# A change to a kernel

A Trainium2 kernel in raw Bass. Each change is traced through the code before it is run; then its result is given, and at the end why.

## The inputs

The reference program's inputs, by name, type and shape:

~~~text
x: float32 [2, 1024, 256]
ctx_1024: float32 [2, 154, 256]
g_xattn: float32 [4]
g_ffn: float32 [4]
L0_xattn_Wq: float32 [256, 256]
L0_xattn_Wk: float32 [256, 256]
L0_xattn_Wv: float32 [256, 256]
L0_xattn_gru_wih: float32 [768, 256]
L0_xattn_gru_whh: float32 [768, 256]
L0_xattn_gru_bih: float32 [768]
L0_xattn_gru_bhh: float32 [768]
L0_xattn_slot_norm_w: float32 [256]
L0_xattn_input_norm_w: float32 [256]
L0_ffn_packed_weight: int32 [16384]
L0_ffn_weight_scale: float32 [1]
L0_ffn_bias: float32 [256]
L1_xattn_wq: float32 [256, 256]
L1_xattn_bq: float32 [256]
L1_xattn_wk: float32 [256, 256]
L1_xattn_bk: float32 [256]
L1_xattn_wv: float32 [256, 256]
L1_xattn_bv: float32 [256]
L1_xattn_wo: float32 [256, 256]
L1_xattn_bo: float32 [256]
L1_ffn_weight: float32 [256, 256]
L1_ffn_aux_weight1: float32 [256, 256]
L1_ffn_aux_weight2: float32 [256, 256]
L1_ffn_bias: float32 [256]
L2_xattn_Wq: float32 [256, 256]
L2_xattn_bq: float32 [256]
L2_xattn_Wk: float32 [256, 256]
L2_xattn_bk: float32 [256]
L2_xattn_Wv: float32 [256, 256]
L2_xattn_bv: float32 [256]
L2_xattn_Wo: float32 [256, 256]
L2_xattn_bo: float32 [256]
L2_ffn_Wr: float32 [8, 256]
L2_ffn_br: float32 [8]
L2_ffn_W1: float32 [8, 1024, 256]
L2_ffn_b1: float32 [8, 1024]
L2_ffn_W2: float32 [8, 256, 1024]
L2_ffn_b2: float32 [8, 256]
L3_xattn_Wq: float32 [256, 256]
L3_xattn_bq: float32 [256]
L3_xattn_Wk: float32 [256, 256]
L3_xattn_bk: float32 [256]
L3_xattn_Wv: float32 [256, 256]
L3_xattn_bv: float32 [256]
L3_ffn_router_w: float32 [32, 256]
L3_ffn_router_bias: float32 [32]
L3_ffn_gate_w: float32 [32, 128, 256]
L3_ffn_up_w: float32 [32, 128, 256]
L3_ffn_down_w: float32 [32, 256, 128]
L3_ffn_sgate_w: float32 [512, 256]
L3_ffn_sup_w: float32 [512, 256]
L3_ffn_sdown_w: float32 [256, 512]
~~~

## The kernel

This version passes the check below. Parts that the changes do not touch are left out, as marked.

~~~python
from contextlib import ExitStack
import concourse.bass as bass
from concourse import mybir
F32 = mybir.dt.float32
BF16 = mybir.dt.bfloat16
I32 = mybir.dt.int32
U32 = mybir.dt.uint32
ALU = mybir.AluOpType
ACT = mybir.ActivationFunctionType
AX = mybir.AxisListType
P = 128
B, S, D, M = 2, 1024, 256, 154
C = D // P
T = B * S // P
GT = 4
GN = GT * P
G = T // GT
GB = G // B
MR = M - P
BM = B * M
# ... lines 21 to 29 left out
LN_EPS, RMS_EPS = 1e-5, 1e-6
RSQRT_MAGIC = 0x5F3759DF
NEWTON = 3
class Chain:
    def __init__(self, eng, sem, per_turn=0, turn=0):
        self.eng, self.sem, self.n = eng, sem, 0
        self.base, self.per_turn = turn * per_turn, per_turn
    def step(self, ins):
        ins.then_inc(self.sem, 1)
        self.n += 1
    def settle(self, n=None):
        self.eng.wait_ge(self.sem, self.base + (self.n if n is None else n))
# ... lines 42 to 45 left out
        self.sem, self.base, n = sem, {}, 0
# ... lines 47 to 60 left out
def build(nc, d, out, last_stage):
    ctx = ExitStack()
    with ctx:
        def sb(name, shape, dt=F32):
            return ctx.enter_context(nc.sbuf_tensor(name, shape, dt))
        def sem(name):
            return ctx.enter_context(nc.semaphore(name))
# ... lines 68 to 70 left out
        bank = [psum[:, i] for i in range(8)]
        x_tok = sb("x_tok", [P, T, D])
        ident = sb("ident", [P, P])
        ones = sb("ones", [P, P])
        ctxT = sb("ctxT", [P, C, BM])
        tanh_g = sb("tanh_g", [P, 8])
        arena = sb("arena", [P, 32768])
# ... lines 78 to 83 left out
            return arena[:, at:at + cols]
        xn = sb("xn", [P, G, GT, D])
        xq = sb("xq", [P, 2, GT * D], BF16)
        xnT = sb("xnT", [P, 2, C, GN])
        stats = sb("stats", [P, 2, GT, 6])
        meanvar = sb("meanvar", [P, 2, GT, 2])
        add_row = sb("add_row", [P, 5, D])
        ident_bf = sb("ident_bf", [P, P], BF16)
        scrap = sb("scrap", [P, 64])
        scraps = iter(range(64))
        def take_wait(dve):
            k = next(scraps)
            dve.memset(scrap[:, k:k + 1], 0.0)
        nwt = sb("nwt", [P, 2, 3, T])
        hT = carve(C * T * P).rearrange("p (c n) -> p c n", c=C)
        wqkv0 = carve(3 * C * D).rearrange("p (w c n) -> p w c n", w=3, c=C)
        wih = carve(C * 3 * D).rearrange("p (c n) -> p c n", c=C)
        whh = carve(C * 3 * D).rearrange("p (c n) -> p c n", c=C)
        vec0 = carve(16 * C).rearrange("p (v c) -> p v c", c=C)
        sq = carve(2 * C * GN).rearrange("p (q c n) -> p q c n", q=2, c=C)
        PnT = carve(C * BM).rearrange("p (c n) -> p c n", c=C)
        kvT = carve(2 * C * BM).rearrange("p (w c n) -> p w c n", w=2, c=C)
        kqT = carve(C * BM).rearrange("p (c n) -> p c n", c=C)
        vW = carve(B * 3 * D).rearrange("p (b n) -> p b n", b=B)
        vWr = carve(B * 3 * D).rearrange("p (b n) -> p b n", b=B)
# ... lines 109 to 114 stand in the diff
        gate_r = carve(2 * GN).rearrange("p (q n) -> p q n", q=2)
        gate_z = carve(2 * GN).rearrange("p (q n) -> p q n", q=2)
        gate_u = carve(2 * GN).rearrange("p (q n) -> p q n", q=2)
        cand = carve(2 * GN).rearrange("p (q n) -> p q n", q=2)
        small = carve(256)
        rms16 = small[:, 0:T]
        mx = small[:, 16:32].rearrange("p (k b q) -> p k b q", k=2, b=B)[:, :, :, 0:2]
# ... lines 122 to 128 stand in the diff
        unpacked = sb("unpacked", [P, C, D // 4], I32)
        tern = sb("tern", [P, C, D], BF16)
        qT = xnT[:].bitcast(BF16)
        wscale = sb("wscale", [P, 1])
        amax = sb("amax", [P, G, 3, GT])
        used[0] = 0
        wmha = carve(2 * 4 * C * D).rearrange("p (l w c n) -> p l w c n", l=2, w=4, c=C)
        vmha = carve(2 * 4 * C).rearrange("p (l v c) -> p l v c", l=2, v=4)
        qhT = carve(2 * C * GN).rearrange("p (u c n) -> p u c n", u=2, c=C)
        keys = carve(C * B * 2 * M).rearrange("p (c b h m) -> p c b h m", c=C, b=B, h=2)
        ctxR = carve(C * B * P).rearrange("p (c b n) -> p c b n", c=C, b=B)
        vals = carve(B * H * P + P)
        valsR = carve(B * 4 * P + P)
        probs = carve(2 * H * M).rearrange("p (u h m) -> p u h m", u=2, h=H)
        probsR = carve(2 * H * 32).rearrange("p (u h m) -> p u h m", u=2, h=H)
        probsT = carve(2 * 20 * P).rearrange("p (u h m) -> p u h m", u=2, h=20)
        headsT = carve(2 * C * GN).rearrange("p (u c n) -> p u c n", u=2, c=C)
        smax = carve(2 * H).rearrange("p (u h) -> p u h", u=2)
        nmax = carve(2 * H).rearrange("p (u h) -> p u h", u=2)
        hsum = carve(2 * H).rearrange("p (u h) -> p u h", u=2)
        rsum = carve(2 * H).rearrange("p (u h) -> p u h", u=2)
        bvrow = carve(C * P).rearrange("p (c n) -> p c n", c=C)
        mask16 = sb("mask16", [P, 2])
        mask32 = sb("mask32", [P, 4])
# ... lines 153 to 177 left out
        vals6 = carve(B * D).rearrange("p (b n) -> p b n", b=B)
        vals6R = carve(B * D).rearrange("p (b n) -> p b n", b=B)
        sc6 = carve(2 * GT * M).rearrange("p (u t m) -> p u t m", u=2, t=GT)
        probs6T = carve(2 * GN).rearrange("p (u n) -> p u n", u=2)
        probs6R = carve(2 * GN).rearrange("p (u n) -> p u n", u=2)
# ... lines 183 to 195 left out
        hshared = arena[:, 30720:30720 + 2048].rearrange("p (h n) -> p h n", n=GN)
# ... lines 197 to 204 left out
        before = sb("before", [P, P], BF16)
# ... lines 206 to 211 left out
        for s_, E_, K_, NT_, region in ((5, E2, 1, NT2, xq[:].rearrange("p u n -> p (u n)").bitcast(F32)),
# ... lines 213 to 218 left out
            route[s_] = dict(
                E=E_, K=K_, NT=NT_,
# ... lines 221 to 241 left out
        def head_steps():
            for n in range(-1, T + 1):
# ... lines 244 to 257 left out
                yield n, ops
# ... lines 259 to 292 left out
        vals_ready = series("vals_ready", {l: B for l in range(2)})
# ... lines 294 to 328 left out
            sem(k) for k in ("scored6", "scores_read6", "max_ready6", "exp_ready6", "turned6", "main_copied6",
                             "rest_copied6", "pv_done6"))
        consts_made = sem("consts_made")
        gains_ready = sem("gains_ready")
        dve_step = sem("dve_step")
        xn_ready = Alternate(series("xn_ready_even", {s: G for s in (0, 2, 4, 6)}), series("xn_ready_odd", {s: G for s in (1, 3, 5, 7)}))
        turned = series("turned", {s: G * C for s in (0, 1, 3, 5, 6, 7)})
        xnT_ready = series("xnT_ready", {s: G * C for s in (0, 1, 3, 5, 6, 7)})
        h_ready = sem("h_ready")
        c_sq = sem("c_sq")
        c_ms = sem("c_ms")
        c_rms = sem("c_rms")
        c_pn = sem("c_pn")
        c_kv = sem("c_kv")
        c_kv_copied = sem("c_kv_copied")
        c_kq = sem("c_kq")
        c_kq_copied = sem("c_kq_copied")
        c_vw = sem("c_vw")
        c_vw_copied = sem("c_vw_copied")
        sq_ready = sem("sq_ready")
        ms_ready = sem("ms_ready")
        diag_ready = sem("diag_ready")
        spread_ready = sem("spread_ready")
        spread_copied = sem("spread_copied")
# ... lines 353 to 363 stand in the diff
        cand_ready = sem("cand_ready")
        slotsT_ready = sem("slotsT_ready")
        x_done = Alternate(series("x_done_even", {s: G for s in (0, 2, 4, 6)}), series("x_done_odd", {s: G for s in (1, 3, 5, 7)}))
        xs5 = nc.dram_tensor("xs5", (NT2 * P, D), F32, kind="Internal").ap()
        ys5 = nc.dram_tensor("ys5", (NT2 * P, D), F32, kind="Internal").ap()
        xs7 = nc.dram_tensor("xs7", (NT4 * P, D), F32, kind="Internal").ap()
        ys7 = nc.dram_tensor("ys7", (NT4 * P, D), F32, kind="Internal").ap()
        block = ctx.enter_context(nc.Block())
        def route_constants_gpsimd(pool):
            pool.memset(zeros[:], 0.0).then_inc(route_consts, 1)
            pool.memset(ones_bf[:], 1.0).then_inc(route_consts, 1)
            pool.iota(iota_e[:], [[1, 32]], base=0, channel_multiplier=0,
                      allow_small_or_imprecise_dtypes=True).then_inc(route_consts, 1)
            pool.iota(iota_n[:], [[1, 96]], base=0, channel_multiplier=0,
                      allow_small_or_imprecise_dtypes=True).then_inc(route_consts, 1)
            pool.wait_ge(route_consts, 2)
            pool.affine_select(before[:], ones_bf[:], [[1, P]], ALU.is_gt, 0.0, base=0,
                               channel_multiplier=-1).then_inc(route_consts, 1)
            pool.affine_select(upto[:, 0], ones_bf[:, 0:32], [[1, 32]], ALU.is_gt, 0.0, base=0,
                               channel_multiplier=-1).then_inc(route_consts, 1)
            pool.affine_select(upto[:, 1], ones_bf[:, 0:32], [[1, 32]], ALU.is_ge, 0.0, base=0,
                               channel_multiplier=-1).then_inc(route_consts, 1)
        def place(s, g):
            if s == 7 and g == 2:
                return xnT_more
            return xnT_last if s == 7 and g == 3 else xnT[:, g % 2]
        def route_tensor(pe, s, wr, wr_loaded, free):
            r = route[s]
            E = r["E"]
# ... lines 393 to 407 left out
            for n in range(T):
                dst = bank[4][:, n * E:(n + 1) * E]
                ins = pe.matmul(dst, before[:], r["any_hot"][:, n], start=True, stop=(n == 0))
                if n:
                    ins = pe.matmul(dst, ones_bf[:], r["earlier"][:, n], start=False, stop=True)
# ... lines 413 to 428 left out
        def route_vector(dve, ch, s, br):
            r = route[s]
            E, K, NT = r["E"], r["K"], r["NT"]
            dve.wait_ge(route_consts, 7)
            for g in range(G):
# ... lines 434 to 452 left out
                with nc.allow_low_precision(reason="sums of zeros and ones"):
# ... lines 454 to 470 left out
            dve.tensor_scalar(r["tiles_b"][0:E], ones[0:E], r["count"][0:E, 0:1], None, ALU.mult).then_inc(tiles_ready.sem, 1)
# ... lines 472 to 506 left out
        def shares_vector(dve, ch):
# ... lines 508 to 515 left out
            ch.step(dve.reciprocal(total[:, 0:T], total[:, 0:T]))
# ... lines 517 to 584 left out
            def step(q, u, first=False):
                sp.wait_ge(*in_turned.at(7, 2 * (q + 1)))
                load(q + 2, u)
                if not first:
                    sp.wait_ge(*out_ready.at(7, q))
                    store(q - 1, 1 - u)
# ... lines 591 to 631 left out
            def step(q, u, turn, first=False):
                now, ahead = experts_of(q), experts_of(q + 1)
                hidden(q + 1, 1 - u, ahead)
                turn_in(u, turn)
                output(q, u, now, first)
                turn_hidden(q + 1, 1 - u)
# ... lines 638 to 735 left out
            def step(q, u, first=False):
                sp.wait_ge(*in_turned.at(5, q + 1))
                load(q + 2, u)
                if not first:
                    sp.wait_ge(*out_ready.at(5, q))
                    store(q - 1, 1 - u)
# ... lines 742 to 783 left out
            def step(i, u, turn):
                now, ahead = expert_of(i), expert_of(i + 1)
                hidden(i + 1, 1 - u, ahead)
                turn_in(u, turn)
                output(i, u, now)
                turn_hidden(i + 1, 1 - u)
# ... lines 790 to 862 left out
        def combine_parts(dve, ch, g):
            dve.wait_ge(gathered5_in[g], 16 * GT)
            for n in range(g * GT, (g + 1) * GT):
# ... lines 866 to 868 left out
                yield
            yield from next_norm_parts(dve, ch, 5, g)
        def single_context_tensor(pe):
# ... lines 872 to 876 left out
            pe.matmul(bank[1][:, 0:3], ones[0:3], max6[0:3, 4:7], start=True, stop=True).then_inc(max_spread, 1)
# ... lines 878 to 884 left out
            for b in range(B):
# ... lines 886 to 889 left out
            for b in range(B):
                for c in range(C):
                    ins = pe.matmul(bank[0][0:MR, b * D:(b + 1) * D], ctxT[:, c, b * M + P:(b + 1) * M], w6[:, 1, c],
# ... lines 893 to 909 left out
        def single_context_vector(dve, ch):
# ... lines 911 to 914 left out
            for c in range(C):
                ch.step(dve.tensor_scalar(bq6[:, c], ones[:], vec6[:, 0, c:c + 1], None, ALU.mult))
# ... lines 917 to 923 left out
            ch.step(dve.reciprocal(max6[:, 12:15], max6[:, 8:11]))
# ... lines 925 to 933 left out
            dve.tensor_copy(vals6R[0:MR].rearrange("p b n -> p (b n)"), bank[0][0:MR]).then_inc(ctx6_ready, 1)
# ... lines 935 to 939 left out
        def single_tensor(pe):
            def scores(g):
                b = g // GB
# ... lines 943 to 956 left out
            for g in range(G):
                if g + 1 < G:
                    scores(g + 1)
                u, b = g % 2, g // GB
# ... lines 961 to 968 left out
                for t in range(GT):
                    ins = pe.transpose(bank[5][0:MR, t * P:(t + 1) * P], sc6[:, u, t, P:M], ident[:])
# ... lines 971 to 975 left out
                for t in range(GT):
                    dst = bank[6 + t // 2][:, (t % 2) * D:(t % 2 + 1) * D]
                    pe.matmul(dst, probs6T[:, u, t * P:(t + 1) * P], vals6[:, b], start=True, stop=False)
                    ins = pe.matmul(dst, probs6R[0:MR, u, t * P:(t + 1) * P], vals6R[0:MR, b], start=False, stop=True)
# ... lines 980 to 1000 left out
        def single_vector(dve, ch):
            def scores(g):
                u, b = g % 2, g // GB
# ... lines 1004 to 1015 left out
            def finish(g):
                u = g % 2
                dve.wait_ge(exp_ready6, g + 1)
                ch.step(dve.reciprocal(col6[:, u, 3], col6[:, u, 2]))
                yield
                ch.settle()
                ch.step(dve.tensor_scalar(col6[:, u, 3], col6[:, u, 3], gain(6), None, ALU.mult))
                yield
# ... lines 1024 to 1026 left out
                dve.tensor_copy(probs6R[0:MR, u], bank[5][0:MR]).then_inc(rest_copied6, 1)
                yield
                dve.wait_ge(*row_added.at(6, g + 1))
                ch.settle()
                for t in range(GT):
# ... lines 1032 to 1037 left out
                    yield
# ... lines 1039 to 1052 left out
        def rsqrt_newton(ch, v, y, t):
# ... lines 1054 to 1056 left out
            for _ in range(NEWTON):
# ... lines 1058 to 1060 left out
                yield
# ... lines 1062 to 1064 left out
                yield
# ... lines 1066 to 1068 left out
                yield
            ch.settle(k)
        def layer_norm_parts(dve, ch, s, g):
            u = g % 2
            for t in range(GT):
                ch.step(dve.bn_stats(stats[:, u, t], x_tok[:, g * GT + t]))
                k = ch.n
                yield
# ... lines 1077 to 1080 left out
            yield
# ... lines 1082 to 1085 left out
            yield
            ch.settle(k)
            yield from rsqrt_newton(ch, v, y, t_)
            for t in range(GT):
# ... lines 1090 to 1094 left out
                yield
# ... lines 1096 to 1099 left out
        def run(parts, between=()):
            between = iter(between)
            for _ in parts:
# ... lines 1103 to 1112 left out
        def copy_turned(act, s, g, dst):
            for c in range(C):
                act.wait_ge(*turned.at(s, g * C + c + 1))
                act.activation(dst[:, c], bank[c][:], ACT.Copy).then_inc(xnT_ready.sem, 1)
# ... lines 1117 to 1119 left out
        def slot_iterations_gpsimd(pool):
            pool.wait_ge(*xnT_ready.at(0, G * C))
            pool.sem_inc(h_ready, 8)
            def squares(turn, q, first=False):
# ... lines 1124 to 1126 left out
                pool.tensor_tensor(sq[:, q % 2], hT[:, :, q * GN:(q + 1) * GN], hT[:, :, q * GN:(q + 1) * GN],
# ... lines 1128 to 1130 left out
            with pool.Fori(0, ITERS) as it:
                squares(it, G - 1)
                for b in range(B):
                    pool.wait_ge(sinv_ready, it * B + b + 1)
                    if b == 0:
                        pool.wait_ge(h_ready, it * 8 + 8)
                    pool.tensor_tensor(vWs[:, b], vW[:, b], sinv[:, 0, b:b + 1].broadcast_to([P, 3 * D]), ALU.mult)
                    pool.tensor_tensor(vWsr[0:MR, b], vWr[0:MR, b], sinv[0:MR, 1, b:b + 1].broadcast_to([MR, 3 * D]),
                                       ALU.mult).then_inc(vws_ready, 1)
                for q in range(G - 1):
                    squares(it + 1, q)
        def mha_constants_gpsimd(pool):
# ... lines 1143 to 1148 left out
            for c in range(C):
                for b in range(B):
                    pool.tensor_copy(ctxR[:, c, b].rearrange("p (q m) -> p q m", q=4)[:, :, 0:MR],
                                     ctxT[:, c, b * M + P:(b + 1) * M].unsqueeze(1).broadcast_to([P, 4, MR])
                                     ).then_inc(ctxR_made, 1)
        def mha_gpsimd(pool, l, k):
            s = 2 + 2 * l
            for n in range(T):
# ... lines 1157 to 1159 left out
                for half in range(2):
# ... lines 1161 to 1166 left out
                    pool.tensor_tensor(probsR[:, u, hs, 0:MR], probs[:, u, hs, P:M],
                                       rsum[:, u, hs].unsqueeze(2).broadcast_to([P, 8, MR]), ALU.mult).then_inc(half_scaled.sem, 1)
# ... lines 1169 to 1178 left out
        def context_slots_tensor(pe):
            pe.wait_ge(*xnT_ready.at(0, G * C))
            pe.wait_ge(c_sq, 1)
            for c in range(C):
                ins = pe.matmul(bank[0][:, 0:BM], ones[:], sq[:, 0, c, 0:BM], start=(c == 0), stop=(c == C - 1))
# ... lines 1184 to 1199 left out
            for b in range(B):
                for k, (lo, n) in enumerate(((0, P), (P, MR))):
                    j = b * 2 + k
                    if j >= 1:
                        pe.wait_ge(c_vw_copied, j)
                    for h in range(2):
                        for c in range(C):
                            ins = pe.matmul(bank[6 + h][0:n, 0:half], kvT[:, 1, c, b * M + lo:b * M + lo + n],
                                            wih[:, c, h * half:(h + 1) * half], start=(c == 0), stop=(c == C - 1))
                    ins.then_inc(c_vw, 1)
        def slot_iterations_tensor(pe):
            pe.wait_ge(c_kq_copied, C)
            pe.wait_ge(c_vw_copied, 4)
            def square_sums(turn, q):
                pe.wait_ge(sq_ready, turn * G + q + 1)
                for t in range(GT):
                    for c in range(C):
                        ins = pe.matmul(bank[0][:, q * GT + t:q * GT + t + 1], sq[:, q % 2, c, t * P:(t + 1) * P],
                                        ones[:, 0:1], start=(c == 0), stop=(c == C - 1))
                    if t == GT - 1:
                        ins.then_inc(ms_ready, 1)
                    yield
            for q in range(G - 1):
                for _ in square_sums(0, q):
# ... lines 1224 to 1230 stand in the diff
                for q in range(G):
                    if q == 0:
                        pe.wait_ge(h_ready, it * 8 + 2)
                    elif q == 1:
                        pe.wait_ge(h_ready, it * 8 + 8)
                    elif q == 2:
                        for _ in square_sums(it, G - 1):
                            pass
                    if q == 3:
                        for k in range(G):
                            spread_group(k, k)
                    main, rem = (bank[2 + 2 * (q % 3)], bank[3 + 2 * (q % 3)])
                    if q == 3:
                        pe.wait_ge(scores_scaled, it * 8 + 2)
                    b = q // GB
                    for dst, lo, n in ((main, 0, P), (rem, P, MR)):
                        for c in range(C):
                            ins = pe.matmul(dst[0:n, :], kqT[:, c, b * M + lo:b * M + lo + n],
                                            hT[:, c, q * GN:(q + 1) * GN], start=(c == 0), stop=(c == C - 1))
                    ins.then_inc(scores_ready, 1)
                def gate_block(k, cols, w, rhs, start, stop, between):
                    ins = None
                    for n, (lhs, r) in enumerate(zip(w, rhs)):
                        next(between, None)
                        ins = pe.matmul(bank[dict(hn=4, r=5, z=6, xn=7)[k]][:], lhs[:, cols], r,
                                        start=(start and n == 0), stop=(stop and n == len(w) - 1))
                    return ins
                def recurrent_part(q, o, between=iter(())):
                    j = 2 * q + o
                    h = [hT[:, c, q * GN:(q + 1) * GN] for c in range(C)]
                    if j == 0:
                        pe.wait_ge(scores_scaled, it * 8 + 6)
                    for k, gate in (("hn", 2), ("r", 0), ("z", 1)):
                        if j >= 1:
                            pe.wait_ge(gate_read[k], it * 8 + j)
                        cols = slice(gate * D + o * P, gate * D + (o + 1) * P)
                        ins = gate_block(k, cols, [whh[:, c] for c in range(C)], h, True, k == "hn", between)
                        if k == "hn":
                            ins.then_inc(gate_done["hn"], 1)
                def input_part(q, o, between=iter(())):
                    j, b = 2 * q + o, q // GB
# ... lines 1272 to 1303 stand in the diff
                    sums = square_sums(it + 1, q - 1)
                    recurrent_part(q, 1, sums)
                    input_part(q, 1, sums)
        def finish_slots_tensor(pe):
            for q in range(G):
                pe.wait_ge(h_ready, 8 * ITERS + (2 * q + 2 if q < 2 else 8))
                for half in range(2):
                    k = 2 * q + half
                    for t in range(2):
                        for c in range(C):
                            n0 = q * GN + (half * 2 + t) * P
                            ins = pe.transpose(bank[k][:, t * D + c * P:t * D + (c + 1) * P],
                                               hT[:, c, n0:n0 + P], ident[:])
                    ins.then_inc(slotsT_ready, 1)
        def ternary_tensor(pe):
            pe.wait_ge(consts_made, 3)
            pe.wait_ge(tern_ready, 4)
            for g in range(G):
                u = g % 2
                pe.wait_ge(xq_ready, g + 1)
                if g == 0:
                    pe.wait_ge(*x_done.at(0, 1))
                for c in range(C):
                    if g >= 1:
# ... lines 1328 to 1342 left out
        def mha_context_tensor(pe, l):
# ... lines 1344 to 1351 left out
            pe.wait_ge(ctxR_made, 4 + C * B)
            for b in range(B):
# ... lines 1354 to 1357 left out
            for b in range(B):
# ... lines 1359 to 1372 left out
        def mha_tensor(pe, l):
            s = 2 + 2 * l
            def turn(g):
                pe.wait_ge(*xn_ready.at(s, g + 1))
                for c in range(C):
                    dst = fill_ring(pe, s, ("turn", g, c))
                    for t in range(GT):
                        ins = pe.transpose(dst[:, t * P:(t + 1) * P], xn[:, g, t, c * P:(c + 1) * P], ident[:])
                    ins.then_inc(ring_filled.sem, 1)
            def query(g):
# ... lines 1383 to 1385 left out
                for o in range(C):
                    dst = fill_ring(pe, s, ("query", g, o))
                    for c in range(C):
                        ins = pe.matmul(dst, wmha[:, l, 0, c, o * P:(o + 1) * P], xnT[:, g % 2, c],
                                        start=(c == 0), stop=(c == C - 1))
                    ins.then_inc(ring_filled.sem, 1)
            def score(n, k):
                g, t, b = n // GT, n % GT, n // (GT * GB)
# ... lines 1394 to 1406 left out
            def weights(n, k):
# ... lines 1408 to 1410 left out
                dst = fill_ring(pe, s, ("weights", n, k))
                for j in range(4):
                    src = probs[:, u, 4 * k + j, 0:P] if k < 4 else probsR[:, u, 4 * j:4 * j + 4].rearrange("p h m -> p (h m)")
                    ins = pe.transpose(dst[:, j * P:(j + 1) * P], src, ident[:])
                ins.then_inc(ring_filled.sem, 1)
            def values(n, c):
                g, t, b, u = n // GT, n % GT, n // (GT * GB), n % 2
# ... lines 1418 to 1440 left out
            pe.wait_ge(*vals_ready.at(l, B))
# ... lines 1442 to 1460 left out
            for g in range(G):
                u = g % 2
                turn_group(pe, 3, g)
                pe.wait_ge(*xnT_ready.at(3, (g + 1) * C))
                if g >= 2:
                    pe.wait_ge(tri_summed, g - 1)
                for t in range(GT):
                    for c in range(C):
                        ins = pe.matmul(bank[4 + 2 * u + t // 2][:, (t % 2) * D:(t % 2 + 1) * D],
                                        xnT[:, u, c, t * P:(t + 1) * P], wtri12[:, 1, c], start=(c == 0), stop=(c == C - 1))
                ins.then_inc(project_ready.sem, 1)
        def context_slots_scalar(act):
            for k in range(4):
                act.wait_ge(c_kv, k + 1)
                act.activation(kvT[:, k // 2, k % 2], bank[1 + k][:, 0:BM], ACT.Copy).then_inc(c_kv_copied, 1)
            for o in range(C):
                act.wait_ge(c_kq, o + 1)
                act.activation(kqT[:, o], bank[1 + o][:, 0:BM], ACT.Copy, scale=vec0[:, SLOTW, o:o + 1]).then_inc(c_kq_copied, 1)
            half = 3 * D // 2
            for b in range(B):
                for k, (dst, n) in enumerate(((vW, P), (vWr, MR))):
                    act.wait_ge(c_vw, b * 2 + k + 1)
                    act.activation(dst[0:n, b, 0:half], bank[6][0:n, 0:half], ACT.Copy)
                    act.activation(dst[0:n, b, half:], bank[7][0:n, 0:half], ACT.Copy).then_inc(c_vw_copied, 1)
# ... lines 1485 to 1494 stand in the diff
                    act.activation(e_main[:, b], e_main[:, b], ACT.Exp, bias=mneg[:, 0, b:b + 1], scale=D ** -0.5,
                                   accum_out=ssum[:, 0, b:b + 1]).then_inc(exp_ready, 1)
                    act.activation(e_rem[0:MR, b], e_rem[0:MR, b], ACT.Exp, bias=mneg[0:MR, 1, b:b + 1], scale=D ** -0.5,
                                   accum_out=ssum[0:MR, 1, b:b + 1]).then_inc(exp_ready, 1)
                def gates(q, o):
                    j = 2 * q + o
                    for k, dst, bias, fn in (("hn", gate_u, 5, ACT.Identity), ("r", gate_r, 0, ACT.Tanh),
                                             ("z", gate_z, 1, ACT.Tanh)):
                        act.wait_ge(gate_done[k], it * 8 + j + 1)
                        if k == "hn" and j >= 2:
                            act.wait_ge(h_ready, 8 + it * 8 + j - 1)
                        act.activation(dst[:, o], bank[dict(hn=4, r=5, z=6)[k]][:], fn, bias=bsum[:, bias, o:o + 1],
                                       scale=0.5).then_inc(gate_read[k], 1)
                def candidate(q, o):
# ... lines 1509 to 1526 stand in the diff
                    gates(q, 0)
                    gates(q, 1)
                    candidate(q, 0)
                    candidate(q, 1)
        def ternary_scalar(act):
            for g in range(G):
                if g >= 2:
                    act.wait_ge(*project_ready.at(1, g - 1))
                for c in range(C):
                    act.wait_ge(*turned.at(1, g * C + c + 1))
                    act.activation(qT[:, g % 2, c, 0:GN], bank[c].bitcast(BF16)[:, 0:GN], ACT.Copy).then_inc(xnT_ready.sem, 1)
        def empty_ring(eng, l, op, copy):
            s = 2 + 2 * l
            r = ring[op]
            if (eng is nc.scalar) != (r % 2 == 0):
                return
            src = bank[2 + r % 2]
            eng.wait_ge(*ring_filled.at(s, r + 1))
            if op[0] == "turn":
                g, c = op[1:]
                copy(xnT[:, g % 2, c], src, None).then_inc(ring_read[r % 2].sem, 1)
            elif op[0] == "query":
                g, o = op[1:]
                copy(qhT[:, g % 2, o], src, vmha[:, l, 0, o:o + 1]).then_inc(ring_read[r % 2].sem, 1)
# ... lines 1551 to 1555 left out
        def mha_scalar(act, l):
            s = 2 + 2 * l
            def copy(dst, src, bias):
                if bias is None:
                    return act.activation(dst, src, ACT.Copy)
                return act.activation(dst, src, ACT.Identity, bias=bias)
# ... lines 1562 to 1590 left out
                for o in range(C):
                    act.wait_ge(tri_folded, k * C + o + 1)
                    act.activation(wtri12[:, k, o], bank[2 + o][:, 0:D], ACT.Copy).then_inc(tri_copied, 1)
            for g in range(G + 1):
                if g < G:
                    if g >= 2:
                        act.wait_ge(*project_ready.at(3, g - 1))
                    copy_turned(act, 3, g, xnT[:, g % 2])
                if g >= 1:
                    act.wait_ge(tri_summed, g)
                    r = tri_out[:, (g - 1) % 2]
                    act.activation(r, r, ACT.Tanh).then_inc(tri_tanh, 1)
        def context_slots_vector(dve):
            dve.wait_ge(w0_loaded, 6 * 16)
            ch = Chain(dve, sem("ctx_steps"))
            ch.step(dve.tensor_tensor(bsum[:, 0:2], vec0[:, BIH:BIH + 2], vec0[:, BHH:BHH + 2], ALU.add))
            ch.settle()
            dve.tensor_scalar(bsum[:, 0:2], bsum[:, 0:2], 0.5, None, ALU.mult).then_inc(c_rms, 1)
            dve.tensor_scalar(bsum[:, 5], vec0[:, BHH + 2], 0.5, None, ALU.mult).then_inc(c_rms, 1)
            dve.wait_ge(c_ms, 1)
            v, y, t_ = (spread[:, k, 0:BM] for k in range(3))
            ch.step(dve.tensor_scalar(v, bank[0][:, 0:BM], 1.0 / D, RMS_EPS, ALU.mult, ALU.add))
            ch.settle()
            for _ in rsqrt_newton(ch, v, y, t_):
                pass
# ... lines 1616 to 1622 stand in the diff
                ch = Chain(dve, steps, SLOT_STEPS, it)
                def diagonal(q, col, j):
                    if j >= 2:
                        dve.wait_ge(spread_ready, it * 8 + j - 1)
                    dve.tensor_tensor(diag[:, q % 2].rearrange("p (t n) -> p t n", t=GT),
                                      ident[:].unsqueeze(1).broadcast_to([P, GT, P]),
                                      col.unsqueeze(2).broadcast_to([P, GT, P]), ALU.mult).then_inc(diag_ready, 1)
                dve.wait_ge(ms_ready, it * G + G)
                v, t_ = nwt[:, 0, 0], nwt[:, 0, 2]
                ch.step(dve.tensor_scalar(v, bank[0][:, 0:T], 1.0 / D, RMS_EPS, ALU.mult, ALU.add))
                ch.settle()
                for _ in rsqrt_newton(ch, v, rms16, t_):
                    pass
                for q in range(G):
                    diagonal(q, rms16[:, q * GT:(q + 1) * GT], q)
                def scale_scores(q):
                    b, n0 = q // GB, (q % GB) * GN
                    main, rem = (bank[2 + 2 * (q % 3)], bank[3 + 2 * (q % 3)])
                    dve.wait_ge(scores_ready, it * G + q + 1)
                    dve.wait_ge(spread_copied, it * 8 + q + 1)
                    take_wait(dve)
                    for k, (src, dst, n) in enumerate(((main, e_main, P), (rem, e_rem, MR))):
                        dve.tensor_tensor_reduce(dst[0:n, b, n0:n0 + GN], src[0:n, :], spread[0:n, q], 1.0, -3.0e38,
                                                 ALU.mult, ALU.max, mx[0:n, k, b, q % GB:q % GB + 1]).then_inc(scores_scaled, 1)
                def negated_max(b):
                    dve.wait_ge(scores_scaled, it * 8 + 4 * b + 4)
                    for k, n in enumerate((P, MR)):
                        ch.step(dve.tensor_reduce(mneg[0:n, k, b:b + 1], mx[0:n, k, b], AX.X, ALU.max, negate=True))
                    ch.settle()
                    dve.tensor_scalar(mneg[:, 0, b:b + 1], mneg[:, 0, b:b + 1], D ** -0.5, None, ALU.mult)
                    dve.tensor_scalar(mneg[0:MR, 1, b:b + 1], mneg[0:MR, 1, b:b + 1], D ** -0.5, None,
                                      ALU.mult).then_inc(max_ready, 1)
                def inverse_sums(b):
# ... lines 1656 to 1673 stand in the diff
                def argument(q, o):
                    j = 2 * q + o
                    dve.wait_ge(gate_read["r"], it * 8 + j + 1)
                    ch.step(dve.scalar_tensor_tensor(gate_u[:, o], gate_r[:, o], 1.0, gate_u[:, o], ALU.add, ALU.mult))
                    ch.settle()
                    dve.wait_ge(gate_done["xn"], it * 8 + j + 1)
                    dve.tensor_tensor(cand[:, o], bank[7][:], gate_u[:, o], ALU.add).then_inc(gate_read["xn"], 1)
                def new_slots(q, o):
                    j = 2 * q + o
                    h = hT[:, o, q * GN:(q + 1) * GN]
                    dve.wait_ge(cand_ready, it * 8 + j + 1)
                    dve.wait_ge(gate_read["z"], it * 8 + j + 1)
                    dve.wait_ge(gate_done["xn"], it * 8 + 2 * q + 2)
                    ch.step(dve.tensor_tensor(gate_r[:, o], h, cand[:, o], ALU.subtract))
                    ch.settle()
                    ch.step(dve.scalar_tensor_tensor(gate_r[:, o], gate_z[:, o], 1.0, gate_r[:, o], ALU.add, ALU.mult))
                    ch.settle()
                    dve.scalar_tensor_tensor(h, gate_r[:, o], 0.5, cand[:, o], ALU.mult, ALU.add).then_inc(h_ready, 1)
                scale_scores(0)
                scale_scores(1)
                negated_max(0)
                scale_scores(2)
                scale_scores(3)
# ... lines 1697 to 1707 stand in the diff
                new_slots(0, 0)
                new_slots(0, 1)
                for q in range(1, G):
                    argument(q, 0)
                    argument(q, 1)
                    new_slots(q, 0)
                    new_slots(q, 1)
                ch.close()
        def unpack_ternary_vector(dve):
            dve.wait_ge(w1_loaded, 2 * 16)
            for k in range(4):
                if k:
                    dve.wait_ge(tern_ready, k)
                dve.tensor_scalar(unpacked[:], packed[:], 2 * k, 3, ALU.arith_shift_right,
                                  ALU.bitwise_and).then_inc(unpacked_ready, 1)
                dve.wait_ge(unpacked_ready, k + 1)
                dve.tensor_scalar(tern[:, :, k * 64:(k + 1) * 64], unpacked[:], -1.0, None, ALU.add).then_inc(tern_ready, 1)
        def quantise(dve, ch, g):
            top, scale, back = (amax[:, g, k] for k in range(3))
            dve.wait_ge(*xn_ready.at(1, g + 1))
            ch.step(dve.tensor_reduce(top, xn[:, g], AX.X, ALU.max, apply_absolute_value=True))
            k = ch.n
            yield
            ch.settle(k)
            ch.step(dve.tensor_scalar(top, top, 1e-5, None, ALU.max))
            k = ch.n
            yield
            ch.settle(k)
            ch.step(dve.reciprocal(scale, top))
            k = ch.n
            yield
# ... lines 1739 to 1742 left out
            yield
# ... lines 1744 to 1748 left out
            yield
# ... lines 1750 to 1753 left out
            yield
# ... lines 1755 to 1758 left out
        def finish_slots_vector(dve, ch):
            dve.wait_ge(gains_ready, 1)
            def finish(g):
                for k in (2 * g, 2 * g + 1):
# ... lines 1763 to 1769 left out
                    yield
                yield from next_norm_parts(dve, ch, 0, g)
                if last_stage >= 1:
                    yield from quantise(dve, ch, g)
            for g in range(0, G, 2):
                together(finish(g), finish(g + 1))
        def next_norm_parts(dve, ch, s, g):
            if s < last_stage:
                dve.wait_ge(*x_done.at(s, g + 1))
                yield from layer_norm_parts(dve, ch, s + 1, g)
        def ternary_vector(dve, ch):
            def finish(g):
                dve.wait_ge(*project_ready.at(1, g + 1))
                dve.wait_ge(*row_added.at(1, g + 1))
                for t in range(GT):
# ... lines 1785 to 1789 left out
                    yield
                yield from next_norm_parts(dve, ch, 1, g)
            for g in range(0, G, 2):
                together(finish(g), finish(g + 1))
        def mha_context_vector(dve, ch, l):
# ... lines 1795 to 1810 left out
            for c in range(C):
                dve.tensor_scalar(bvrow[:, c], ones[:], vmha[:, l, 2, c:c + 1], None, ALU.mult).then_inc(bv_ready.sem, 1)
            for o in range(C):
                dve.wait_ge(*context_done.at(l, o + 1))
                for b in range(B):
# ... lines 1816 to 1820 left out
            for b in range(B):
# ... lines 1822 to 1843 left out
        def mha_vector(dve, ch, l):
            s = 2 + 2 * l
            def copy(dst, src, bias):
                if bias is None:
                    return dve.tensor_copy(dst, src)
                return dve.tensor_scalar(dst, src, bias, None, ALU.add)
# ... lines 1850 to 1858 left out
            def inverse_sums(n, half):
                dve.wait_ge(*pair_exp.at(s, 4 * n + 2 * half + 2))
                dve.reciprocal(rsum[:, n % 2, 8 * half:8 * half + 8], hsum[:, n % 2, 8 * half:8 * half + 8]).then_inc(half_sums.sem, 1)
# ... lines 1862 to 1870 left out
            for n, ops in head_steps():
# ... lines 1872 to 1889 left out
                for op in ops:
                    if op[0] == "project":
                        for _ in norm:
                            pass
                        finish(op[1])
                        norm = next_norm_parts(dve, ch, s, op[1])
            for _ in norm:
                pass
        def tri_vector(dve, ch):
            def finish(g):
# ... lines 1900 to 1902 left out
                yield
                yield from next_norm_parts(dve, ch, 3, g)
# ... lines 1905 to 1913 left out
        def _(sp):
# ... lines 1915 to 1975 left out
        def _(pool):
            pool.memset(ones[:], 1.0).then_inc(consts_made, 1)
            pool.wait_ge(consts_made, 1)
            pool.affine_select(ident[:], ones[:], [[-1, P]], ALU.is_equal, 0.0, base=0,
# ... lines 1980 to 2015 left out
        def _(pe):
# ... lines 2017 to 2046 left out
        def _(act):
            act.wait_ge(gains_loaded, 16)
            act.activation(tanh_g[:], tanh_g[:], ACT.Tanh).then_inc(gains_ready, 1)
            for g in range(G):
                copy_turned(act, 0, g, hT[:, :, g * GN:(g + 1) * GN])
# ... lines 2052 to 2073 left out
        def _(dve):
# ... lines 2075 to 2106 left out
def kernel(**inputs):
# ... lines 2108 to 2114 left out
    lay = {
        "x": a["x"].reshape(B * S, D),
# ... lines 2117 to 2151 left out
    out = nc.dram_tensor("out_x", (B * S, D), F32, kind="ExternalOutput").ap()
    build(nc, d, out, LAST)
    r = run_bass_kernel_spmd(nc, [{f"in_{k}": v for k, v in lay.items()}], core_ids=[0])
    return r.results[0]["out_x"].reshape(B, S, D)
~~~

## The check

Each version is built for the chip and then run in the instruction-level simulator with its race detector on. The run must end, and the outputs must be finite and agree with the reference within bounds. A version can fail by a data race, a semaphore race, a deadlock, NaN or inf, wrong values, a read of memory that it has not written, or a refusal by the build. The simulator fills memory that was never written with NaN and refuses most reads of bytes that still belong to an earlier tile.

## Change 1, to the kernel above

~~~diff
--- before.py
+++ after.py
@@ -109,6 +109,7 @@
         vWs = carve(B * 3 * D).rearrange("p (b n) -> p b n", b=B)
         vWsr = carve(B * 3 * D).rearrange("p (b n) -> p b n", b=B)
         diag = carve(2 * GN).rearrange("p (q n) -> p q n", q=2)
+        sinv_rep = diag[:, 0].rearrange("p (k b n) -> p k b n", k=2, b=B)
         spread = carve(G * GN).rearrange("p (q n) -> p q n", q=G)
         e_main = carve(B * S).rearrange("p (b n) -> p b n", b=B)
         e_rem = carve(B * S).rearrange("p (b n) -> p b n", b=B)
@@ -122,7 +123,6 @@
         mneg = small[:, 32:36].rearrange("p (k b) -> p k b", k=2)
         ssum = small[:, 36:40].rearrange("p (k b) -> p k b", k=2)
         sinv = small[:, 40:44].rearrange("p (k b) -> p k b", k=2)
-        rinv = small[:, 48:64]
         bsum = small[:, 64:64 + 8 * C].rearrange("p (v c) -> p v c", c=C)
         BIH, BHH, SLOTW, INW = 0, 3, 6, 7
         packed = sb("packed", [P, C, D // 4], I32)
@@ -353,11 +353,10 @@
         scores_ready = sem("scores_ready")
         scores_scaled = sem("scores_scaled")
         max_ready = sem("max_ready")
-        rinv_ready = sem("rinv_ready")
+        sinv_spread = sem("sinv_spread")
         exp_ready = sem("exp_ready")
         sinv_ready = sem("sinv_ready")
         vws_ready = sem("vws_ready")
-        rowsum_ready = sem("rowsum_ready")
         attn_ready = sem("attn_ready")
         gate_done = {k: sem(f"gate_{k}_done") for k in ("hn", "r", "z", "xn")}
         gate_read = {k: sem(f"gate_{k}_read") for k in ("hn", "r", "z", "xn")}
@@ -1224,7 +1223,7 @@
                     pass
             with pe.Fori(0, ITERS) as it:
                 def spread_group(q, j):
-                    pe.wait_ge(diag_ready, it * 8 + j + 1)
+                    pe.wait_ge(diag_ready, it * G + j + 1)
                     if j >= 1:
                         pe.wait_ge(spread_copied, it * 8 + j)
                     pe.matmul(bank[1][:], ones[:], diag[:, q % 2], start=True, stop=True).then_inc(spread_ready, 1)
@@ -1272,32 +1271,30 @@
                     n0 = (q % GB) * GN
                     e = [e_main[:, b, n0:n0 + GN], e_rem[0:MR, b, n0:n0 + GN]]
                     pe.wait_ge(attn_ready, it * G + q + 1)
+                    if o == 0 and q % GB == 0:
+                        pe.wait_ge(vws_ready, it * B + b + 1)
                     for k, gate in (("r", 0), ("z", 1), ("xn", 2)):
                         if k == "xn" and j >= 1:
                             pe.wait_ge(gate_read["xn"], it * 8 + j)
                         cols = slice(gate * D + o * P, gate * D + (o + 1) * P)
                         gate_block(k, cols, [vWs[:, b], vWsr[0:MR, b]], e, k == "xn", True, between).then_inc(gate_done[k], 1)
-                def row_sums(b):
-                    pe.wait_ge(vws_ready, it * B + b + 1)
-                    for t in range(S // P):
-                        col = bank[0][:, T + b * 8 + t:T + b * 8 + t + 1]
-                        pe.matmul(col, e_main[:, b, t * P:(t + 1) * P], sinv[:, 0, b:b + 1], start=True, stop=False)
-                        ins = pe.matmul(col, e_rem[0:MR, b, t * P:(t + 1) * P], sinv[0:MR, 1, b:b + 1],
-                                        start=False, stop=True)
-                        if t == S // P - 1:
-                            ins.then_inc(rowsum_ready, 1)
-                        yield
+                def row_sums(q):
+                    j, b = 4 + q, q // GB
+                    n0 = (q % GB) * GN
+                    pe.wait_ge(sinv_spread, it * B + b + 1)
+                    pe.wait_ge(spread_copied, it * 8 + max(4, j - 1))
+                    dst = bank[(q + 1) % 2][:]
+                    pe.matmul(dst, sinv_rep[:, 0, b], e_main[:, b, n0:n0 + GN], start=True, stop=False)
+                    pe.matmul(dst, sinv_rep[0:MR, 1, b], e_rem[0:MR, b, n0:n0 + GN], start=False,
+                              stop=True).then_inc(spread_ready, 1)
                 recurrent_part(0, 0)
-                for _ in row_sums(0):
-                    pass
-                spread_group(0, 4)
-                spread_group(1, 5)
-                sums = row_sums(1)
-                input_part(0, 0, sums)
-                recurrent_part(0, 1, sums)
+                row_sums(0)
+                row_sums(1)
+                input_part(0, 0)
+                recurrent_part(0, 1)
                 input_part(0, 1)
-                spread_group(2, 6)
-                spread_group(3, 7)
+                row_sums(2)
+                row_sums(3)
                 for q in range(1, G):
                     recurrent_part(q, 0)
                     input_part(q, 0)
@@ -1485,10 +1482,8 @@
         def slot_iterations_scalar(act):
             act.wait_ge(c_rms, 2)
             with act.Fori(0, ITERS) as it:
-                def copy_spread(j, q):
-                    act.wait_ge(spread_ready, it * 8 + j + 1)
-                    if j >= 4:
-                        act.wait_ge(scores_scaled, it * 8 + 2 * q + 2)
+                def copy_spread(q):
+                    act.wait_ge(spread_ready, it * 8 + q + 1)
                     act.activation(spread[:, q], bank[1][:], ACT.Copy).then_inc(spread_copied, 1)
                 def exponentials(b):
                     act.wait_ge(max_ready, it * B + b + 1)
@@ -1509,18 +1504,12 @@
                     j = 2 * q + o
                     act.wait_ge(gate_read["xn"], it * 8 + j + 1)
                     act.activation(cand[:, o], cand[:, o], ACT.Tanh, bias=vec0[:, BIH + 2, o:o + 1]).then_inc(cand_ready, 1)
-                for q in range(GB):
-                    copy_spread(q, q)
-                for q in range(GB, G):
-                    copy_spread(q, q)
+                for q in range(G):
+                    copy_spread(q)
                 exponentials(0)
                 exponentials(1)
-                copy_spread(4, 0)
-                copy_spread(5, 1)
                 gates(0, 0)
                 gates(0, 1)
-                copy_spread(6, 2)
-                copy_spread(7, 3)
                 candidate(0, 0)
                 candidate(0, 1)
                 for q in range(1, G):
@@ -1616,7 +1605,7 @@
             for c in range(C):
                 dve.scalar_tensor_tensor(PnT[:, c], ctxT[:, c], vec0[:, INW, c:c + 1], y, ALU.mult,
                                          ALU.mult).then_inc(c_pn, 1)
-        SLOT_STEPS = 2 + 3 * NEWTON + 2 * 2 + 2 * 1 + 2 * 1 + 8 * 3
+        SLOT_STEPS = 2 + 3 * NEWTON + 2 * 2 + 2 * 1 + 4 * 1 + 8 * 3
         def slot_iterations_vector(dve):
             steps = sem("slot_steps")
             with dve.Fori(0, ITERS) as it:
@@ -1656,18 +1645,18 @@
                     dve.wait_ge(exp_ready, it * 4 + 2 * b + 2)
                     ch.step(dve.reciprocal(sinv[:, 0, b:b + 1], ssum[:, 0, b:b + 1]))
                     dve.reciprocal(sinv[0:MR, 1, b:b + 1], ssum[0:MR, 1, b:b + 1]).then_inc(sinv_ready, 1)
-                def inverse_row_sums(b):
-                    dve.wait_ge(rowsum_ready, it * B + b + 1)
-                    r = rinv[:, b * 8:b * 8 + 8]
-                    ch.step(dve.tensor_scalar(r, bank[0][:, T + b * 8:T + b * 8 + 8], RMS_EPS, None, ALU.add))
                     ch.settle()
-                    dve.reciprocal(r, r).then_inc(rinv_ready, 1)
-                    dve.wait_ge(rinv_ready, it * B + b + 1)
-                    for q in range(b * GB, (b + 1) * GB):
-                        diagonal(q, rinv[:, q * GT:(q + 1) * GT], 4 + q)
+                    dve.wait_ge(sinv_ready, it * B + b + 1)
+                    dve.tensor_scalar(sinv_rep[:, 0, b], ones[:], sinv[:, 0, b:b + 1], None, ALU.mult)
+                    dve.tensor_scalar(sinv_rep[0:MR, 1, b], ones[0:MR], sinv[0:MR, 1, b:b + 1], None,
+                                      ALU.mult).then_inc(sinv_spread, 1)
                 def attention(q):
                     b, n0 = q // GB, (q % GB) * GN
+                    dve.wait_ge(spread_ready, it * 8 + 4 + q + 1)
+                    dve.tensor_scalar(spread[:, q], bank[(q + 1) % 2], RMS_EPS, None, ALU.add).then_inc(spread_copied, 1)
                     dve.wait_ge(spread_copied, it * 8 + 4 + q + 1)
+                    ch.step(dve.reciprocal(spread[:, q], spread[:, q]))
+                    ch.settle()
                     dve.tensor_tensor(e_main[:, b, n0:n0 + GN], e_main[:, b, n0:n0 + GN], spread[:, q], ALU.mult)
                     dve.tensor_tensor(e_rem[0:MR, b, n0:n0 + GN], e_rem[0:MR, b, n0:n0 + GN], spread[0:MR, q],
                                       ALU.mult).then_inc(attn_ready, 1)
@@ -1697,11 +1686,9 @@
                 negated_max(1)
                 inverse_sums(0)
                 inverse_sums(1)
-                inverse_row_sums(0)
                 attention(0)
                 attention(1)
                 argument(0, 0)
-                inverse_row_sums(1)
                 argument(0, 1)
                 attention(2)
                 attention(3)
~~~

### Trace

1. The hunks in order.
 - `sinv_rep` is added as a view of `diag[:, 0]`. Since GN = 512 = 2·2·128, the shape [k=2, b=2, n=128] fits exactly.
 - `rinv` (16 columns of `small`), `rinv_ready` and `rowsum_ready` go; `sinv_spread` comes.
 - `spread_group` now waits `diag_ready` at it*G+j+1 instead of it*8+j+1.
 - `input_part` gains a `vws_ready` wait. `row_sums(q)` becomes two matmuls of replicated inverse sums against `e_main`/`e_rem`, into `bank[(q + 1) % 2]`, incrementing `spread_ready`.
 - ScalarE keeps only four `copy_spread(q)` and loses the four late ones.
 - `SLOT_STEPS` has 4*1 where one 2*1 stood.
 - `inverse_sums` writes `sinv_rep`; `inverse_row_sums` goes; `attention` adds RMS_EPS from PSUM and takes the reciprocal. The two `inverse_row_sums` calls go.

2. Values. The stationary operand `sinv_rep[:, 0, b]` is [128,128] with column m equal to sinv. Since a matmul computes lhsT.T @ rhs, out[m, n] is the sum over p of sinv[p]·e[p, n], the same in every row m. The remainder uses 26 partitions on both operands. The output is [128, 512] fp32, exactly one bank. The old path formed the same sum, added RMS_EPS, inverted and spread it through `diag`. The new order of spread, add and invert gives the same quantity, and `spread[0:MR, q]` still serves the remainder.

3. Counters per turn. `diag_ready`: only `diagonal(q, rms16..., q)` remains, so 4 increments, and j = 0..3 waits for it*4+1..it*4+4. `spread_ready`: 4 from `spread_group`, 4 from `row_sums`, total 8, so the it*8 bases in `diagonal` and `copy_spread` hold. `spread_copied`: 4 from ScalarE, 4 from VectorE, total 8. `sinv_spread`: 2, waited at it*B+b+1. These agree.

4. Chain count. First `v` step plus the Newton part are the unchanged 2+9. `negated_max` gives 2·2, `inverse_sums` gives 2·1, `attention` gives 4·1, and `argument` plus `new_slots` give 8·3. That is the new constant, 45; the removed `inverse_row_sums` accounted for the old 2·1.

5. Can `spread_copied`, now raised by two engines, be met by the wrong increment? VectorE reaches `attention(0)` only after `dve.wait_ge(spread_copied, it * 8 + q + 1)` with q=3, so ScalarE's four are in. In the next turn ScalarE waits for `spread_ready` (it+1)*8+1, which needs `diag_ready`, which VectorE raises after `attention(3)` has waited for its own count 8. The two sets never mix.

6. The alias of `diag[:, 0]`. Its last TensorE reader as a diagonal is `spread_group(2, 2)`; count 4 of `spread_copied`, held by VectorE before `inverse_sums`, follows it. Writes for b=0 and b=1 occupy separate 128-column blocks, so writing b=1 while `row_sums(0)` reads b=0 does not overlap. Next turn `diagonal(0)` rewrites the bytes without a spread wait, but `attention(3)` already waited `spread_ready` it*8+8, the last `row_sums`. The alias is safe.

7. Are the operands of `sinv_rep` settled? The first reciprocal is a chain step followed by `ch.settle()`; the second is waited by `dve.wait_ge(sinv_ready, it * B + b + 1)`. The two replicating writes end with one increment on the later; VectorE is a strict FIFO with a pipeline drain between dependent issue, as the Trainium skill's VectorE page describes, so the increment on the second covers the first. Both `e` tiles are exponentiated because `exp_ready` it*4+2*b+2 was awaited. Settled.

8. Bank 1. `row_sums(0)` waits count max(4,3)=4, after ScalarE's last bank-1 copy. `row_sums(2)` waits 5, raised by `attention(0)`'s read of bank 1. The next turn's `spread_group(0, 0)` needs `diag_ready`, raised after `attention(2)`. No collision there.

9. Bank 0 also holds the square sums in columns 0..15. `row_sums(1)` overwrites them; VectorE's `v` read came before its `diagonal` calls, and TensorE waits count 4, so that read is over. `row_sums(3)` waits 6, after `attention(1)`. The question is whether `square_sums(it + 1, 0)` can write bank 0 while `attention(3)` reads it, or be lost under `row_sums(3)`. It is issued after `row_sums(3)`, inside `recurrent_part(1, 1, sums)`, following `pe.wait_ge(gate_read["hn"], it * 8 + j)` with j=3. The third such increment is from `gates(1, 0)`, which waited `h_ready` 8+it*8+1, raised by `new_slots(0, 0)`. VectorE issues that after `attention(3)` waited for its bank read to finish. Closed without the unprinted pool lines. Later square sums come later still.

10. Accumulation bits. Each `row_sums` opens with start=True over the whole bank and finishes before another matmul group in it begins. Square-sum groups open and close one column at a time, so a start clearing the bank's bits harms no open group.

11. Removed waits. Old `row_sums` waited `vws_ready`. `input_part(0, 0)` now waits it*2+1 and `input_part(2, 0)` it*2+2; other (q, o) follow them in TensorE order. ScalarE's `scores_scaled` wait guarded overwriting `spread`; that writer is now VectorE, which waited `scores_scaled` it*8+8 in `negated_max(1)`. Next-turn `copy_spread(q)` follows `attention` through `diag_ready` and `spread_ready`. For `sinv`, the pool's reads precede `vws_ready`, which TensorE takes before gates that VectorE awaits, so a next-turn rewrite is ordered.

12. `attention(q)` scales `e` in place only after `spread_ready` it*8+4+q+1, when the matmul reading that slice is complete. The add is awaited through `spread_copied`, the in-place reciprocal through `ch.settle()`. All are fp32, with one PSUM input on VectorE, which is allowed.

13. Cycle check. TensorE runs `recurrent_part(0, 0)`, sums 0 and 1, then `input_part(0, 0)`, which needs `attn_ready` 1 and `vws_ready` 1. VectorE supplies the first in `attention(0)`; the pool supplies the second after `sinv_ready` and last turn's `h_ready`. VectorE's `argument(0, 0)` and `argument(0, 1)` need gates from TensorE's two input parts, which precede sums 2 and 3 and wait `attn_ready` only for attention 0. Then `attention(2)` needs sum 2, which waits count 5, long raised. ScalarE's `gates(0, 0)`, `gates(0, 1)` no longer sit around copies. On the last trip, q=3, `input_part(3, 1)` waits `attn_ready` it*4+4, raised before `new_slots(0, 0)`. No cycle appears.

14. Forecast: the change should pass. The riskiest new access is `row_sums` in bank 0 beside the square sums, closed by `act.wait_ge(h_ready, 8 + it * 8 + j - 1)` reaching TensorE through `gate_read["hn"]`. Remaining doubt is in unprinted uses of the removed names.

Verdict before the run: it passes the check (chance of passing: 88 in 100).

### Result

The version passed the check.

## Why change 1 passed

A near version failed with a data race:

~~~text
RaceCondition: Single-core race (core 0)
READ(arena) without proper synchronization with prior op WRITE(arena) which is Pool instruction #24, but this READ is only synchronized with Pool instructions through #23.
Prior Instruction I-337 :  PL TensorTensor wait:S[h_ready]>=R[Pool_tmp_322] out=[dt.float32@arena_set+16320:[[32768, 128], [1, 768]]] in=[dt.float32@arena_set+13248:[[32768, 128], [1, 768]], dt.float32@arena_set+30696:[[32768, 128], [0, 768]]] op=AluOpType.mult 
[cut]
~~~

From that version to this one:

~~~diff
--- before.py
+++ after.py
@@ -1224,5 +1224,5 @@
             with pe.Fori(0, ITERS) as it:
                 def spread_group(q, j):
-                    pe.wait_ge(diag_ready, it * 8 + j + 1)
+                    pe.wait_ge(diag_ready, it * G + j + 1)
                     if j >= 1:
                         pe.wait_ge(spread_copied, it * 8 + j)
@@ -1272,4 +1272,6 @@
                     e = [e_main[:, b, n0:n0 + GN], e_rem[0:MR, b, n0:n0 + GN]]
                     pe.wait_ge(attn_ready, it * G + q + 1)
+                    if o == 0 and q % GB == 0:
+                        pe.wait_ge(vws_ready, it * B + b + 1)
                     for k, gate in (("r", 0), ("z", 1), ("xn", 2)):
                         if k == "xn" and j >= 1:
~~~

The easiest break is the removed wait. The old `row_sums` took `pe.wait_ge(vws_ready, it * B + b + 1)`, and that also protected the later reads of `vWs` and `vWsr` in `input_part`. The new `row_sums` reads `sinv_rep` and waits `sinv_spread`, a VectorE count that says nothing about Pool's writes of `vWs` and `vWsr` in this turn. `attn_ready` is VectorE's too. So the line in `input_part` under `if o == 0 and q % GB == 0` carries the ordering: thresholds it*2+1 at q=0 and it*2+2 at q=2, with later reads behind it in TensorE order.

The near version lacked it. I-337 is a Pool multiply of 768 columns waiting on `h_ready`. Its output lies 3072 words above its input, which is two 1536-column carves, so it is the write of `vWs[:, 0]`. The message does not name the reader; likely it is the matmul in `input_part(0, 0)`.

The near version also kept `it * 8` for `diag_ready`, now raised 4 times a turn. The second turn would ask for 9 where two turns can raise at most 8, a hang if ITERS exceeds 1 (its value is not printed; not run). `it * G` closes it.

The deciding rule, from code and message: with no barrier between, a cross-engine read of a compute instruction's write needs a wait that follows, directly or through other engines, an increment on that write, on a later compute instruction of that engine, or on or after a later drain of that engine.

The trace in hindsight. The forecast was right. Step 11 decided it, by listing the removed `vws_ready` wait and finding its replacement; step 3 closed the `diag_ready` base. The recount agrees: 45 chain steps (11+4+2+4+24), `spread_ready` 8, `spread_copied` 8, `diag_ready` 4.

Step 7 is false in its ground: "with a pipeline drain between dependent issue". The VectorE page calls that drain a start-to-start gap, "not a data-visibility fence". What the code offers is the increment on the second of two in-order writes; the simulator accepts it, which settles nothing for the chip.

Step 14 ranks the bank 0 access as riskiest; the near run shows the `vws_ready` wait was the one that mattered, though the trace did close it. The pass settles the doubt about unprinted uses of removed names.

To carry over. When a producer-consumer block is rewritten to read a different buffer, list every later read on that engine that its old wait also covered, and recompute each per-turn semaphore base whose increments were cut.
